# A change to a kernel

A Trainium2 kernel in raw Bass. Each change is traced through the code before it is run; then its result is given, and at the end why.

## The inputs

From the reference program:

~~~python
kernel_name = 'mk_conv_attn_hybrid_d2_conv_nchw128_r2_a4537f'
~~~

The reference program's inputs, by name, type and shape:

~~~text
x: float32 [4, 64, 32, 32]
L0_conv_ln1_w: float32 [64]
L0_conv_ln1_b: float32 [64]
L0_conv_qkv_w: float32 [192, 64]
L0_conv_proj_w: float32 [64, 64]
L0_conv_proj_b: float32 [64]
L0_conv_ln2_w: float32 [64]
L0_conv_ln2_b: float32 [64]
L0_conv_fc1_w: float32 [128, 64]
L0_conv_fc1_b: float32 [128]
L0_conv_fc2_w: float32 [64, 128]
L0_conv_fc2_b: float32 [64]
L1_attn_Wq: float32 [512, 64]
L1_attn_Wk: float32 [512, 64]
L1_attn_Wv: float32 [512, 64]
L1_attn_Wu: float32 [64, 512]
L1_attn_bu: float32 [64]
L1_ffn_W: float32 [64, 64]
L1_ffn_V: float32 [64, 64]
L1_ffn_gamma: float32 [64]
L1_ffn_beta: float32 [64]
~~~

## The kernel

This version passes the check below. Parts that the changes do not touch are left out, as marked.

~~~python
from contextlib import ExitStack
import concourse.bass as bass
from concourse import mybir
F32 = mybir.dt.float32
BF16 = mybir.dt.bfloat16
I32 = mybir.dt.int32
ALU = mybir.AluOpType
ACT = mybir.ActivationFunctionType
AX_X = mybir.AxisListType.X
P = 128
B, C, N = 4, 64, 1024
HALF = N // 2
H0 = 4
HD = C // H0
HP = P // H0
KT = N // P
PARTS = 3
RUNS = (((0, 0), (1, 1)), ((0, 1), (0, 2)), ((1, 0), (2, 0)))
TERMS = sum(len(r) for r in RUNS)
KQ = TERMS * HD
PART_OF_ROW = tuple(sum((tuple(term[q] for term in r) for r in RUNS), ()) for q in range(2))
QT = KT // 2
ROWS = H0 * QT
PIECES = ROWS * 2
UNITS = KT * 2
H1 = 8
W = 32
TQ = 4
TG = HALF // TQ
NG = P // (H1 * TQ)
GU = TG // NG
GK = W + TQ
BLOCKS = HALF // W
BK = 2 * W
BQ = H1 * W
PAD = W - 1
XW = HALF + W
WX_PARTS = B + 1
STAGES = 4
TOKS = 2
PAIRS = BLOCKS // 2
PPS = PAIRS // STAGES
PPT = PAIRS // TOKS
UPS = GU // STAGES
UPB = UPS // 2
RC = HALF // STAGES
GSEL = 2
UPG = GU // GSEL
UQ = NG * TQ
M1_ROWS = GSEL * PARTS * UPG
MASKED = -1e30
L = 8
CH = HALF // L
RUNNERS = 2
BR = B // RUNNERS
COLS = BR * CH
FIRSTS = (6, 0, 0)
WARM = sum(L - first for first in FIRSTS[:-1])
ALL_PASSES = 2 * CH
START_TOL = 2.0 ** -18
GRAM_LIMIT = 4.0
VECTORS = ["ln1_w", "ln1_b", "proj_b", "ln2_w", "ln2_b", "fc1_b", "fc2_b", "attn_b", "gamma", "beta"]
FIRST = {"mean_c": P, "center": P, "vectors": len(VECTORS), "eye": C, "wq": P, "wk": P, "wv": P}
REST = {"ident": P, "mean_all": P, "shift_half": P, "den_select": P, "window_mask": UPB * 2 * GK + P,
        "block_ones": C, "unit_tokens": P, "part_scale": 4, "wproj": C, "wproj_c": P, "wfc1": 2 * P, "wfc2": C, "w_in": P, "v_rec": P}
EARLY = {"w1q": H1 * C, "w1k": H1 * C, "w1v": H1 * C, "w1u": H1 * C, "unit_select": UPG * P}
def layernorm_stages(b, which, i=0):
    return [(n, b, which, i) for n in ("ln_mean", "ln_square", "ln_var", "ln_scale")]
def project_stages(b):
    return [*layernorm_stages(b, 1), ("project", b), ("split", b), ("project_v", b)]
def max_stages(b, half, units, done=0):
    pieces = [("max_piece", b, half, i) for i in range(done, PIECES)]
    per = -(-len(pieces) // (units - 1))
    out = [pieces[i * per:(i + 1) * per] for i in range(units - 1)]
    return out + [[("max_neg", b, half), ("max_rows", b, half), ("max_parts", b, half)]]
def mlp_stages(b):
    return [("den", b), ("den_exp", b), ("o_norm", b, 0), ("o_norm", b, 1), ("proj", b), *layernorm_stages(b, 2), ("fc1", b), ("fc2", b)]
# ... lines 78 to 91 left out
UNIFY_CUT = 3
MAX_UNITS = 7
VALUES_AFTER = 4
MAX_EARLY = 4
FIRST_GAP = 3
COST = {"scores": 1.71, "values": 1.77, "max_piece": 0.62}
def unify_parts(b):
    return 2 if b == B - 1 else 1
def out_stages(b, i):
    return [*layernorm_stages(b, 4, i), ("wx", b, i)]
# ... lines 102 to 118 left out
        first = unify[0] + out_stages(b, 0)
        out[at:] = merged(out[at:], first)
    return out + unify[-1]
def rest_stages(b):
    return [*mlp_stages(b), *layernorm_stages(b, 3), *window_stages(b), *out_stages(b, 0)]
def attend_stages(b):
    out = []
    for half in range(2):
# ... lines 127 to 139 left out
ROOM = {"ln_mean": 4.11, "ln_square": 1.1, "ln_var": 2.94, "ln_scale": 1.52, "den": 1.74, "den_exp": 0.55,
# ... lines 141 to 143 left out
LAST_CUT = 1
RELAY_AT = 3
# ... lines 146 to 153 left out
        first = project_stages(b + 1) if b < B - 1 else []
# ... lines 155 to 170 left out
def build(nc, a, out):
    with ExitStack() as ctx:
        def sb(name, shape, dt=F32):
            return ctx.enter_context(nc.sbuf_tensor(name, shape, dt))
        def sem(name):
            return ctx.enter_context(nc.semaphore(name))
        pack = {n: sb("s_" + n, [P, sum(cols.values())]) for n, cols in (("first", FIRST), ("rest", REST))}
        zs = sb("zs", [P, TG * H1 * TQ])
        pack["early"] = zs[:, 0:sum(EARLY.values())]
        t = {}
        for which, cols in (("first", FIRST), ("rest", REST), ("early", EARLY)):
            at = 0
            for n, width in cols.items():
                t[n] = pack[which][:, at:at + width]
                at += width
# ... lines 186 to 188 left out
        t["wfc1"] = t["wfc1"].rearrange("p (a m) -> p a m", a=2)
        t["unit_select"] = t["unit_select"][0:M1_ROWS + UQ, :].rearrange("p (u m) -> p u m", u=UPG)
        eps = sb("eps", [P, 1])
        unit_sel = sb("unit_sel", [M1_ROWS + UQ, UPG, P], BF16)
        win_mask = sb("win_mask", [TQ, UPB * 2 * GK + P], BF16)
        abd = sb("abd", [P, H1, P])
# ... lines 195 to 197 left out
        X = sb("X", [P, B, HALF])
# ... lines 199 to 212 left out
        QX = [x[0:KQ + PARTS, :, :, :] for x in QX_all]
        KX = [x[0:KQ + PARTS, :, :, :] for x in KX_all]
        VT = [sb(f"VT{i}", [P, KT, H0, HP]) for i in range(2)]
# ... lines 216 to 225 left out
        rstep = sb("rstep", [P, 2, HALF])
        o_norm = sb("o_norm", [P, 2, HALF])
        x1 = sb("x1", [P, HALF])
        hid = o_norm
        x2s = [sb(f"x2_{i}", [P, HALF]) for i in range(2)]
        idle = [x[:, :, :, :].rearrange("p a h n -> p (a h n)").bitcast(F32) for x in (QX_all[B % 2], KX_all[B % 2])]
        last_rlog, last_rden = (idle[0][:, i * 2 * HALF:(i + 1) * 2 * HALF].rearrange("p (a n) -> p a n", a=2) for i in range(2))
        last_rstep = idle[1][:, 0:2 * HALF].rearrange("p (a n) -> p a n", a=2)
        last_ln = {n: idle[i // 2][:, i % 2 * HALF + (i // 2) * 2 * HALF:][:, 0:HALF]
                   for i, n in enumerate(("ln_d", "ln_q", "ln_l", "ln_r"))}
        xh = sb("xh", [P, HALF])
        xp = sb("xp", [P, XW])
        xn = xp[:, PAD:PAD + HALF]
        xbd16 = sb("xbd16", [P, 2, XW], BF16)
        z = sb("z", [P, BLOCKS, H1, W])
        z16 = zs[:, 0:TG * H1 * TQ // 2].bitcast(BF16).rearrange("p (t h q) -> p t h q", h=H1, q=TQ)
        y1 = zs[:, :].rearrange("p (h n) -> p h n", h=H1)
        x_tok = sb("x_tok", [P, PAIRS, P])
        sel = z[:, :, :, :].rearrange("p i h q -> p (i h q)").bitcast(BF16)[:, 0:2 * PARTS * TERMS * C]
        sel = sel.rearrange("p (q r t m) -> p q r t m", q=2, r=PARTS, t=TERMS)
        neg_m1 = sb("neg_m1", [P, GSEL, PARTS, 2 * UPG])
        m1_hi = sb("m1_hi", [PARTS * 2 * UPG, GSEL, P], BF16)
        m1_rest = sb("m1_rest", [PARTS * 2 * UPG, GSEL, P])
        m1_mid = sb("m1_mid", [PARTS * 2 * UPG, GSEL, P], BF16)
        m1_part = sb("m1_part", [M1_ROWS + UQ, GSEL, P], BF16)
        p1 = sb("p1", [P, 2, 2, PPS * BQ])
        x3 = sb("x3", [P, B, HALF])
        wx = sb("wx", [P, L, B, CH])
        ys = probs[:, 0, :, :].rearrange("p a n -> p (a n)").rearrange("p (s b c) -> p s b c", s=L, b=B)
        y0 = sb("y0", [P, B, CH])
        y0n, ydiff = (x[:, 0:B * CH].rearrange("p (b c) -> p b c", b=B) for x in (ln_q, ln_l))
        stat = sb("stat", [P, 16])
        bn_parts = sb("bn_parts", [P, WX_PARTS, 6])
        flag = sb("flag", [1, 2], I32)
        res = probs[:, 1, :, :]
        T = ctx.enter_context(nc.psum_tensor("T", [P, 3, 512], F32))
        O = ctx.enter_context(nc.psum_tensor("O", [P, 512], F32))
        R = ctx.enter_context(nc.psum_tensor("R", [P, 4, 512], F32))
        scratch = nc.dram_tensor("qk_scratch", [B, 2, 2, PARTS, HD, H0, HALF], BF16, kind="Internal").ap()
        names = """x0_in first_in x_in rest_in early_in fills pool_fills unit_sel_done abd_mm gbd_mm abd_done
            ln_ctr ln_sq ln_var ln_log ln_rstd ln_norm
            bias_mm bias_done fold_mm fold_done qk_mm v_mm qk_hi qk_rst qk_mid qk_lo qk_dram qk_in v_copied
            max_mm max_red negmax negmax_t mx_h mx_r mx_m mx_done shift_in
            st_mm exp_done pv_mm o_copied den_mm den_log rden_done den_prod rden_new o_normed proj_mm x1_done
            fc1_mm gelu_done fc2_mm x2_done
            xp_pad xbd_cast z_mm z_copied z_cast tok_mm tok_copied
            sel_zero sel_done lay_mm lay_in lay_in2
            sw_mm sw_max m1_rep m1_t m1_h m1_r m1_m m1_done
            s1_mm p1_exp den1_mm den1_log rden1_done pv1_mm y1_done fin_mm x3_even x3_done
            wx_mm wx_copied bn_part bn_own bn_mm bn_mean bn_shift bn_sq bn_var bn_log bn_rstd bn_a bn_b bn_done
            gram_mm gram_sum gram_share ydiff_m pre_mm y_done ends_mm y0_moved y0_done ydiff_a ydiff_b
            dmax_t flag_a flag_b xpre_mm xy_done xends_mm xy0_done res_done xres_done out_done""".split()
        g = {n: sem(n) for n in names}
        def half_rows(h):
            return slice(h * C, (h + 1) * C)
        def qk_rows(q, half):
            return half_rows(q ^ half)
        def bias_bank(half):
            return (R[:, 3, :], O[:, :])[half]
        timeline = order_of_stages()
        lns = [a for name, *a in timeline if name == "ln_mean"]
        def ln_no(b, which, i=0):
            return lns.index([b, which, i])
        def ln_cols(b, which, i):
            r0, r1 = unify_rounds(b, i) if which == 4 else (0, STAGES)
            return slice(r0 * RC, r1 * RC)
        def ln_in(b, which, i):
            return {1: X[:, b, :], 2: x1[:, :], 3: x2s[b % 2][:, :], 4: x3[:, b, :]}[which][:, ln_cols(b, which, i)]
        def apart(b, which=2):
            return b == B - 1 and which in (2, 3)
        def ln_bufs(b, which, i=0):
            return {n: x[:, ln_cols(b, which, i)] for n, x in (last_ln if apart(b, which) else own_ln).items()}
        def ln_bank(b, which, i, k):
            if apart(b, which):
                bank = T[:, k, :]
            elif which == 4 and i + 1 < unify_parts(b):
                bank = R[:, 3 - k, :]
            elif which == 4 and b == B - 1:
                bank = T[:, k, :]
            else:
                bank = R[:, k, :]
            return bank[:, ln_cols(b, which, i)]
        def chunks(b, i):
            c = ln_cols(b, 4, i)
            return slice(c.start // L, c.stop // L)
        def wx_bank(b, i):
            return R[:, 2 if i + 1 < unify_parts(b) else 1, :][:, ln_cols(b, 4, i)]
        def ln_dst(b, which, i=0):
            if which < 3:
                return x_ln[:, :]
            if which == 3:
                return xn
            return ln_bufs(b, which, i)["ln_d"] if (b, which) == (B - 2, 4) else xh[:, ln_cols(b, which, i)]
        def pair(b):
            return T[:, 0:2, :] if apart(b) else R[:, 0:2, :]
        def single(b):
            return T[:, 2, :] if apart(b) else R[:, 0, :]
        LAID = 4 * H0 - 1
        QK_READS = sum(len(r) // len({term[q] for term in r}) for r in RUNS for q in range(2))
        def laid(h, n):
            return 4 * h + n
        def lay_bank(q, half):
            return (R[:, half, :] if q else (R[:, 2, :], O[:, :])[half])
        def v_bank(b):
            return R[:, 2 if b < 2 else 0, :]
        def recip_bufs(b):
            return (last_rlog, last_rden, last_rstep) if apart(b) else (rlog[:, :, :], rden[:, :, :], rstep[:, :, :])
        def unify_rounds(b, i):
            return (0, STAGES) if unify_parts(b) == 1 else ((0, UNIFY_CUT), (UNIFY_CUT, STAGES))[i]
        def ring_count(name, b, *rest):
            if name == "scores":
                return "exp_done", (b * UNITS + rest[0]) * H0 + rest[1] + 1
            if name == "max_piece":
                return "max_red", (2 * b + rest[0]) * PIECES + rest[1] + 1
            return "mx_r", 2 * b + rest[0] + 1
        banks = [T[:, 0, :], T[:, 1, :], T[:, 2, :], R[:, 3, :], R[:, 0, :], R[:, 1, :], R[:, 2, :]]
        OWN, LENT = (0, 1, 2), (3, 6)
        ring, ring_free, lent_free, norm_free = {}, {}, {}, []
        def plan_ring():
            shared, owner, turn = (*OWN, 3), {}, {}
            for at, (name, b, *rest) in enumerate((*a, None)[:max(2, len(a))] for a in timeline):
                item = (name, b, *rest)
                if item == ("project_v", 1):
# ... lines 349 to 364 left out
        plan_ring()
        def unify_bank(b, i, odd):
            return R[:, (2 if i + 1 < unify_parts(b) else 0) + odd, :]
        def s1_bank(b, r):
            return T[:, 0:2, :] if b == B - 1 and r % 2 else R[:, 2:4, :]
        def den1_bank(b, r):
            return R[:, 0:2, :]
        def pv1_bank(b, r):
            return [T[:, 2, :], O[:, :]] if b == B - 1 else [R[:, 0, :], R[:, 1, :]]
        def win_bank(b, r):
            return R[:, 2:4, :] if b == B - 1 and r % 2 == 0 else R[:, 0:2, :]
        def z_banks(b):
            return 4 if b == B - 1 else 2
        def rden1(b, r):
            return last_rden if b == B - 1 and r % 2 else rden[:, :, :]
        def rnn_bank(step, i):
            bank = (T[:, 0, :], T[:, 1, :], T[:, 2, :], R[:, 3, :])[2 * i + step % 2]
            return bank[:, 0:COLS].rearrange("p (b c) -> p b c", b=BR)
        own_ln = {"ln_d": ln_d[:, :], "ln_q": ln_q[:, :], "ln_l": ln_l[:, :], "ln_r": ln_r[:, :]}
        def run(stages):
            for name, *args in timeline:
                if name in stages:
                    stages[name](*args)
        block = ctx.enter_context(nc.Block())
        @block.sync
        def _(sp):
            def load_x(b0, b1, signal):
                for half in range(2):
                    sp.dma_start(X[half_rows(half), b0:b1, :],
                                 a["x"][b0:b1, :, half * HALF:(half + 1) * HALF].rearrange("b c n -> c b n")).then_inc(g[signal], 16)
            load_x(0, 1, "x0_in")
            sp.dma_start(pack["first"][:], a["first"]).then_inc(g["first_in"], 16)
            sp.dma_start(pack["early"], a["early"]).then_inc(g["early_in"], 16)
            sp.dma_start(pack["rest"][:], a["rest"]).then_inc(g["rest_in"], 16)
# ... lines 399 to 421 left out
            def shift_rows(b, half):
                sp.wait_ge(g["mx_done"], 2 * b + half + 1)
                for p in range(PARTS):
                    sp.dma_start(QX[b % 2][KQ + p:KQ + p + 1, half, :, :].rearrange("o h (t n) -> o (h t) n", n=P),
                                 mx_part[p * ROWS:(p + 1) * ROWS, :]).then_inc(g["shift_in"], 16)
            run({"split": relayout, "max_parts": shift_rows})
            def store():
                for half in range(2):
                    sp.dma_start(out[:, :, half * HALF:(half + 1) * HALF].rearrange("b c n -> c b n"),
                                 res[half_rows(half), :, :]).then_inc(g["out_done"], 16)
            sp.wait_ge(g["res_done"], 1)
            store()
# ... lines 434 to 456 left out
        def _(pe):
            mm = nc.tensor.matmul
            def keep_clock(n, src=zeros16, bank=T[:, 2, :]):
                for _ in range(n):
                    mm(bank, src[:, 0:P], src[:, 0:512], start=True, stop=True)
# ... lines 462 to 480 left out
            def ln_var(b, which, i):
                if which == 1 and b < 1:
                    keep_clock(5)
                if b == B - 1 and which in (3, 4) and i + 1 == (unify_parts(b) if which == 4 else 1):
                    keep_clock(5, ones16)
                pe.wait_ge(g["ln_sq"], ln_no(b, which, i) + 1)
                mm(ln_bank(b, which, i, 1), t["mean_c"], ln_bufs(b, which, i)["ln_q"], start=True, stop=True).then_inc(g["ln_var"], 1)
# ... lines 488 to 501 left out
            def project_v(b):
                if b == 1:
                    pe.wait_ge(g["abd_done"], 4)
                elif b >= 2:
                    pe.wait_ge(g["qk_rst"], 2 * b + 1)
                for j in range(QT):
                    last = mm(v_bank(b)[:, j * P:(j + 1) * P], x_ln[:, j * P:(j + 1) * P], t["wv"], start=True, stop=True)
                last.then_inc(g["v_mm"], 1)
# ... lines 510 to 548 left out
            def max_rows(b, half):
                pe.wait_ge(g["negmax"], 2 * b + half + 1)
                free = ring_free["max_rows", b, half]
                if free:
                    pe.wait_ge(g[free[0]], free[1])
                mm(ring["max_rows", b, half][0:PARTS * ROWS, 0:P], neg_max[:], t["ident"],
                   start=True, stop=True).then_inc(g["negmax_t"], 1)
            def scores(b, u, h):
                half, j = divmod(u, KT)
                if j == 0 and h == 0:
                    pe.wait_ge(g["shift_in"], 16 * PARTS * (2 * b + half + 1))
                free = ring_free["scores", b, u, h]
                if free:
                    pe.wait_ge(g[free[0]], free[1])
                mm(ring["scores", b, u, h], KX[b % 2][:, j // QT, h, j % QT * P:(j % QT + 1) * P], QX[b % 2][:, half, h, :],
                   start=True, stop=True).then_inc(g["st_mm"], 1)
# ... lines 565 to 578 left out
            def den(b):
                pe.wait_ge(g["o_copied"], 2 * (b + 1))
                if b + 2 < B:
                    pe.wait_ge(g["qk_rst"], 2 * (b + 3))
                    pe.wait_ge(g["v_copied"], b + 3)
                elif not apart(b):
                    pe.wait_ge(g["wx_copied"], b)
                for half in range(2):
                    last = mm(pair(b)[:, half, :], t["den_select"], o_sb[:, half, :], start=True, stop=True)
                last.then_inc(g["den_mm"], 1)
            def proj(b):
                for half in range(2):
                    pe.wait_ge(g["o_normed"], 2 * b + half + 1)
                    last = mm(single(b)[half_rows(half), :], t["wproj"], o_norm[:, half, :], start=True, stop=True)
                last.then_inc(g["proj_mm"], 1)
            def fc1(b):
                pe.wait_ge(g["ln_norm"], ln_no(b, 2) + 1)
                for half in range(2):
                    last = mm(pair(b)[:, half, :], t["wfc1"][half_rows(half), half, :], x_ln[half_rows(half), :], start=True, stop=True)
                last.then_inc(g["fc1_mm"], 1)
            def fc2(b):
                pe.wait_ge(g["gelu_done"], b + 1)
                for half in range(2):
                    last = mm(single(b)[half_rows(half), :], t["wfc2"], hid[:, half, :], start=True, stop=True)
                last.then_inc(g["fc2_mm"], 1)
            def keys(b):
                if b == B - 1:
                    keep_clock(3, ones16)
            def queries(b, h):
                if h == 0:
                    pe.wait_ge(g["ln_norm"], ln_no(b, 3) + 1)
                    if b == B - 1:
                        pe.wait_ge(g["wx_copied"], b)
                if h >= z_banks(b):
                    pe.wait_ge(g["z_copied"], b * H1 + h - z_banks(b) + 1)
                mm(R[:, h % z_banks(b), :], abd[:, h, :], xn, start=True, stop=True).then_inc(g["z_mm"], 1)
            def tokens(b, r):
                pe.wait_ge(g["z_copied"], b * H1 + H1 - z_banks(b) + 1 + r)
                if r == 0:
                    pe.wait_ge(g["xp_pad"], b + 1)
                for k in range(PPT):
                    i = r * PPT + k
                    for odd in range(2):
                        last = mm(R[half_rows(odd), r, k * P:(k + 1) * P], xp[:, (2 * i + odd) * W:(2 * i + odd) * W + BK], t["ident"],
                                  start=True, stop=True)
                last.then_inc(g["tok_mm"], 1)
            def windows(b, r):
                if r == 0:
                    pe.wait_ge(g["xbd_cast"], b + 1)
                    pe.wait_ge(g["z_cast"], H1 * (b + 1))
                if b < B - 1:
                    pe.wait_ge(*((g["sw_max"], b * STAGES + r) if r else (g["tok_copied"], (b + 1) * TOKS)))
                elif r == 1:
                    pe.wait_ge(g["tok_copied"], (b + 1) * TOKS)
                elif r:
                    pe.wait_ge(g["sw_max"], b * STAGES + r - 1)
                for k in range(2):
                    bank = win_bank(b, r)[:, k, :]
                    mm(bank[:, 0:UPB * 2 * GK], win_mask[:, UPB * 2 * GK:], win_mask[:, 0:UPB * 2 * GK], start=True, stop=False)
                    for i in range(UPB):
                        for gi in range(NG):
                            tg = ((r * 2 + k) * UPB + i) * NG + gi
                            last = mm(bank[gi * 32:(gi + 1) * 32, i * 2 * GK:(i + 1) * 2 * GK], z16[:, tg, :, :],
                                      xbd16[:, :, tg * TQ:tg * TQ + GK], start=False, stop=(i == UPB - 1))
                last.then_inc(g["sw_mm"], 1)
            def win_rows(b):
                if b == B - 1:
                    keep_clock(12, ones16)
                pe.wait_ge(g["m1_rep"], b + 1)
                by_head = t["ident"].rearrange("p (g h q) -> p h g q", g=NG, h=H1)
                for gs in range(GSEL):
                    last = mm(R[0:M1_ROWS, 0, gs * P:(gs + 1) * P], neg_m1[:, gs, :, :], by_head, start=True, stop=True)
                last.then_inc(g["m1_t"], 1)
            def blk_scores(b, r):
# ... lines 653 to 655 left out
                        keep_clock(7, ones16)
                    pe.wait_ge(g["m1_done"], b + 1)
                    for free in lent_free[b]:
                        pe.wait_ge(g[free[0]], free[1])
                elif b + 1 < B:
                    pe.wait_ge(g["p1_exp"], n)
                elif r >= 2:
                    pe.wait_ge(g["p1_exp"], n - 1)
                s1 = s1_bank(b, r)
                for half in range(2):
                    for k in range(PPS):
                        i = r * PPS + k
                        by_head = s1[:, half, k * BQ:(k + 1) * BQ].rearrange("p (h q) -> p h q", h=H1)
                        for uu in range(2):
                            mm(by_head[:, :, uu * UQ:(uu + 1) * UQ], unit_sel[:, (i % 4) * 4 + uu * 2 + half, :], m1_part[:, i // 4, :],
                               start=(k == 0 and uu == 0), stop=False)
                for k in range(PPS):
                    for odd in range(2):
                        i = 2 * (r * PPS + k) + odd
                        for half in range(2):
                            last = mm(s1[half_rows(odd), half, k * BQ:(k + 1) * BQ], xp[half_rows(half), i * W:i * W + BK],
                                      z[half_rows(half), i, :, :], start=False, stop=(k + 1 == PPS))
                last.then_inc(g["s1_mm"], 1)
            def blk_den(b, r):
                n = b * STAGES + r
                pe.wait_ge(g["p1_exp"], n + 1)
                if b == B - 1 and r:
                    pe.wait_ge(g["den1_log"], n)
                elif r:
                    pe.wait_ge(g["y1_done"], n)
                for half in range(2):
                    for odd in range(2):
                        last = mm(den1_bank(b, r)[half_rows(half), odd, :], t["block_ones"][half_rows(odd), :], p1[half_rows(odd), r % 2, half, :],
                                  start=True, stop=True)
                last.then_inc(g["den1_mm"], 1)
            def blk_pv(b, r):
                n = b * STAGES + r
                if b < B - 1:
                    pe.wait_ge(g["den1_log"], n + 1)
                elif r:
                    pe.wait_ge(g["y1_done"], n)
                for k in range(PPS):
                    for half in range(2):
                        for odd in range(2):
                            last = mm(pv1_bank(b, r)[odd][half_rows(half), k * BQ:(k + 1) * BQ],
                                      x_tok[half_rows(odd), r * PPS + k, half_rows(half)],
                                      p1[half_rows(odd), r % 2, half, k * BQ:(k + 1) * BQ], start=True, stop=True)
                last.then_inc(g["pv1_mm"], 1)
            def unify(b, h0, i):
                r0, r1 = unify_rounds(b, i)
                if h0 == 0:
                    pe.wait_ge(g["y1_done"], b * STAGES + r1)
                for odd in range(2):
                    for half in range(2):
                        last = mm(unify_bank(b, i, odd)[half_rows(odd ^ half), r0 * RC:r1 * RC], gbd[half_rows(half), h0 + odd, half_rows(half)],
                                  y1[half_rows(half), h0 + odd, r0 * RC:r1 * RC], start=(h0 == 0), stop=(h0 + 2 == H1))
                if h0 + 2 == H1:
                    last.then_inc(g["fin_mm"], 1)
            def wx_(b, i):
                if i == 1:
                    keep_clock(7, ones16)
                pe.wait_ge(g["ln_norm"], ln_no(b, 4, i) + 1)
                mm(wx_bank(b, i), t["w_in"], ln_dst(b, 4, i), start=True, stop=True).then_inc(g["wx_mm"], 1)
            def products():
# ... lines 720 to 725 left out
                for h in range(H1):
                    for half in range(2):
                        last = mm(R[half_rows(half), 2, h * C:(h + 1) * C],
                                  t["w1q"][:, h, :], t["w1k"][:, h, :], start=True, stop=True)
                last.then_inc(g["abd_mm"], 1)
                for h in range(H1):
                    for half in range(2):
                        last = mm(O[half_rows(half), h * C:(h + 1) * C],
                                  t["w1v"][:, h, :], t["w1u"][:, h, :], start=True, stop=True)
                last.then_inc(g["gbd_mm"], 1)
# ... lines 736 to 752 left out
            pe.wait_ge(g["bn_done"], 1)
            def rnn_step(step, first, i, done, at):
                n = at + (step - first) * RUNNERS + i
                bank = rnn_bank(step, i)
                prev = ys[:, step - 1] if step > first else y0
                mm(bank, t["ident"], wx[:, step, i * BR:(i + 1) * BR, :], start=True, stop=False)
                if step > first:
                    pe.wait_ge(done, n - RUNNERS + 1)
                return mm(bank, t["v_rec"], prev[:, i * BR:(i + 1) * BR, :], start=False, stop=True)
            at = 0
            for ps, first in enumerate(FIRSTS):
# ... lines 764 to 767 left out
                for step in range(first, L):
                    for i in range(RUNNERS):
                        rnn_step(step, first, i, g["y_done"], at).then_inc(g["pre_mm"], 1)
                at += (L - first) * RUNNERS
                pe.wait_ge(g["y_done"], at)
                mm(R[:, 0, 0:B], t["shift_half"], ys[:, L - 1, :, CH - 1], start=True, stop=True).then_inc(g["ends_mm"], 1)
            pe.wait_ge(g["ydiff_b"], 1)
            mm(R[0:1, 1, 0:P], stat[:, 12:13], t["ident"], start=True, stop=True).then_inc(g["dmax_t"], 1)
            pe.wait_ge(g["flag_b"], 1)
            moved = pe.value_load(flag[0:1, 0:1])
# ... lines 778 to 786 left out
        def _(act):
            A = nc.scalar.activation
            def ln_square(b, which, i):
                act.wait_ge(g["ln_ctr"], ln_no(b, which, i) + 1)
                A(ln_bufs(b, which, i)["ln_q"], ln_bank(b, which, i, 0), ACT.Square).then_inc(g["ln_sq"], 1)
            def ln_var(b, which, i):
                buf = ln_bufs(b, which, i)
                act.wait_ge(g["ln_var"], ln_no(b, which, i) + 1)
                A(buf["ln_l"], ln_bank(b, which, i, 1), ACT.Ln, bias=eps[:, 0:1]).then_inc(g["ln_log"], 1)
                act.wait_ge(g["ln_log"], ln_no(b, which, i) + 1)
                A(buf["ln_r"], buf["ln_l"], ACT.Exp, scale=-0.5).then_inc(g["ln_rstd"], 1)
            def project(b):
                if b == 1:
                    act.wait_ge(g["lay_mm"], 4 * H0)
                elif b:
                    act.wait_ge(g["qk_dram"], 64 * (b - 1))
                else:
                    act.wait_ge(g["bias_done"], 2)
                for half in range(2):
                    act.wait_ge(g["qk_mm"], 2 * b + half + 1)
                    A(hi_rows[:, half, :], R[:, half, :], ACT.Identity, bias=qk_bias[:, half:half + 1]).then_inc(g["qk_hi"], 1)
            def project_v(b):
                act.wait_ge(g["v_mm"], b + 1)
                if b >= 2:
                    act.wait_ge(g["pv_mm"], UNITS * (b - 1))
                for half in range(2):
                    last = A(VT[b % 2][:, half * QT:(half + 1) * QT, :, 0:HD],
                             v_bank(b).rearrange("p (j a h d) -> p a j h d", j=QT, a=2, h=H0)[:, half], ACT.Copy)
                last.then_inc(g["v_copied"], 1)
            def relay(b, h):
                for n, (q, half) in enumerate(((1, 0), (1, 1), (0, 0), (0, 1))):
                    if h or n != 1:
                        act.wait_ge(g["lay_mm"], 4 * h + n + 1)
                        A((QX, KX)[q][0][0:KQ, half, h, :], lay_bank(q, half)[0:KQ, :], ACT.Copy).then_inc(g["lay_in"], 1)
            def scores(b, u, h):
                n = b * UNITS + u
                if n >= 2 and h == 0:
                    act.wait_ge(g["pv_mm"], n - 1)
                act.wait_ge(g["st_mm"], H0 * n + h + 1)
                A(probs[:, u % 2, h, :], ring["scores", b, u, h], ACT.Exp, scale=HD ** -0.5).then_inc(g["exp_done"], 1)
            def den(b):
                act.wait_ge(g["den_mm"], b + 1)
                A(recip_bufs(b)[0], pair(b), ACT.Ln).then_inc(g["den_log"], 1)
            def den_exp(b):
                act.wait_ge(g["den_log"], b + 1)
                A(recip_bufs(b)[1], recip_bufs(b)[0], ACT.Exp, scale=-1.0).then_inc(g["rden_done"], 1)
            def fc1(b):
                act.wait_ge(g["fc1_mm"], b + 1)
                A(hid[:, :, :], pair(b), ACT.Gelu, bias=fc1_bias[:, 0:1]).then_inc(g["gelu_done"], 1)
                nc.scalar.preload_act_table_set("natural_log_exp_and_others")
            def queries(b, h):
                act.wait_ge(g["z_mm"], b * H1 + h + 1)
                A(z[:, :, h, :], R[:, h % z_banks(b), :].rearrange("p (i q) -> p i q", q=W), ACT.Copy).then_inc(g["z_copied"], 1)
            def blk_scores(b, r):
                n = b * STAGES + r
                act.wait_ge(g["s1_mm"], n + 1)
                if n >= 2:
                    act.wait_ge(g["pv1_mm"], n - 1)
                A(p1[:, r % 2, :, :], s1_bank(b, r), ACT.Exp).then_inc(g["p1_exp"], 1)
            def blk_den(b, r):
                n = b * STAGES + r
                act.wait_ge(g["den1_mm"], n + 1)
                if r and b == B - 1:
                    act.wait_ge(g["rden1_done"], n)
                A(rlog[:, :, :], den1_bank(b, r), ACT.Ln).then_inc(g["den1_log"], 1)
                act.wait_ge(g["den1_log"], n + 1)
                if r >= 2 or (r and b + 1 < B):
                    act.wait_ge(g["y1_done"], n - (b == B - 1))
                A(rden1(b, r), rlog[:, :, :], ACT.Exp, scale=-1.0).then_inc(g["rden1_done"], 1)
            def wx_(b, i):
                act.wait_ge(g["wx_mm"], b + 1 + i)
                A(wx[:, :, b, chunks(b, i)], wx_bank(b, i).rearrange("p (c s) -> p s c", s=L), ACT.Copy).then_inc(g["wx_copied"], 1)
# ... lines 859 to 890 left out
            def states(step, i):
                return A(ys[:, step, i * BR:(i + 1) * BR, :], rnn_bank(step, i), ACT.Sigmoid)
# ... lines 893 to 905 left out
        def _(dve):
            TT, TS, STT = nc.vector.tensor_tensor, nc.vector.tensor_scalar, nc.vector.scalar_tensor_tensor
            def masks():
                dve.wait_ge(g["early_in"], 16)
                dve.wait_ge(g["rest_in"], 16)
                nc.vector.tensor_copy(win_mask[:], t["window_mask"][0:TQ, :])
                for gs in range(GSEL):
                    nc.vector.tensor_copy(m1_part[M1_ROWS:M1_ROWS + UQ, gs, :], t["unit_tokens"][M1_ROWS:M1_ROWS + UQ, :])
                nc.vector.tensor_copy(unit_sel[:], t["unit_select"]).then_inc(g["unit_sel_done"], 1)
            def ln_scale(b, which, i):
                buf = ln_bufs(b, which, i)
                dve.wait_ge(g["ln_rstd"], ln_no(b, which, i) + 1)
                if which == 3 and b:
                    dve.wait_ge(g["s1_mm"], STAGES * b)
                dst, centered = ln_dst(b, which, i), ln_bank(b, which, i, 0)
                if which < 3:
                    last = STT(dst, centered, v[f"ln{which}_w"], buf["ln_r"], ALU.mult, ALU.mult)
                else:
                    last = TT(dst, centered, buf["ln_r"], ALU.mult)
                last.then_inc(g["ln_norm"], 1)
            def project(b):
                if b:
                    dve.wait_ge(g["qk_lo"], b)
                else:
                    for half in range(2):
                        dve.wait_ge(g["bias_mm"], half + 1)
                        nc.vector.tensor_copy(qk_bias[:, half:half + 1], bias_bank(half)[:, 0:1]).then_inc(g["bias_done"], 1)
                    dve.wait_ge(g["bias_done"], 2)
                for half in range(2):
                    dve.wait_ge(g["qk_hi"], 2 * b + half + 1)
                    STT(qk_rest[:, half, :], R[:, half, :], qk_bias[:, half:half + 1], hi_rows[:, half, :], ALU.add, ALU.subtract).then_inc(g["qk_rst"], 1)
            def split(b):
                for half in range(2):
                    dve.wait_ge(g["qk_rst"], 2 * b + half + 1)
                    nc.vector.tensor_copy(mid_rows[:, half, :], qk_rest[:, half, :]).then_inc(g["qk_mid"], 1)
                for half in range(2):
                    dve.wait_ge(g["qk_mid"], 2 * b + half + 1)
                    last = TT(lo_rows[:, half, :], qk_rest[:, half, :], mid_rows[:, half, :], ALU.subtract)
                last.then_inc(g["qk_lo"], 1)
            def relay(b, h):
                if h == 0:
                    dve.wait_ge(g["lay_mm"], 2)
                    nc.vector.tensor_copy(KX[0][0:KQ, 1, 0, :], lay_bank(1, 1)[0:KQ, :]).then_inc(g["lay_in2"], 1)
            def max_piece(b, half, i):
                row, kh = divmod(i, 2)
                n = (2 * b + half) * PIECES + i
                dve.wait_ge(g["max_mm"], n + 1)
                nc.vector.tensor_reduce(part_max[:, row, kh:kh + 1], ring["max_piece", b, half, i], AX_X, ALU.max).then_inc(g["max_red"], 1)
            def max_neg(b, half):
                dve.wait_ge(g["max_red"], (2 * b + half + 1) * PIECES)
                for p in range(PARTS):
                    last = nc.vector.tensor_reduce(neg_max[:, p, :], part_max[:, :, :], AX_X, ALU.max, negate=True)
                last.then_inc(g["negmax"], 1)
            def max_rows(b, half):
                hn = 2 * b + half
                dve.wait_ge(g["negmax_t"], hn + 1)
                rows = ring["max_rows", b, half][0:PARTS * ROWS, 0:P]
                nc.vector.tensor_copy(mx_hi[:], rows).then_inc(g["mx_h"], 1)
                dve.wait_ge(g["mx_h"], hn + 1)
                STT(mx_rest[:], mx_hi[:], t["part_scale"][0:PARTS * ROWS, 2:3], rows, ALU.mult, ALU.add).then_inc(g["mx_r"], 1)
            def max_parts(b, half):
                hn = 2 * b + half
                dve.wait_ge(g["mx_r"], hn + 1)
                nc.vector.tensor_copy(mx_mid[:], mx_rest[:]).then_inc(g["mx_m"], 1)
                dve.wait_ge(g["mx_m"], hn + 1)
                if hn:
                    dve.wait_ge(g["shift_in"], 16 * PARTS * hn)
                STT(mx_part[:], mx_mid[:], t["part_scale"][0:PARTS * ROWS, 3:4], mx_rest[:], ALU.mult, ALU.add).then_inc(g["mx_done"], 1)
            def values(b, u):
                half, j = divmod(u, KT)
                if j < KT - 1:
                    return
                dve.wait_ge(g["pv_mm"], b * UNITS + u + 1)
                if b:
                    dve.wait_ge(g["o_normed"], 2 * b)
                nc.vector.tensor_copy(o_sb[:, half, :], O[:]).then_inc(g["o_copied"], 1)
            def o_norm_(b, half):
                if half == 0:
                    dve.wait_ge(g["rden_done"], b + 1)
                n = 2 * b + half + 1
                _, first, step = (x[:, half, :] for x in recip_bufs(b))
                TT(step, pair(b)[:, half, :], first, ALU.mult).then_inc(g["den_prod"], 1)
                dve.wait_ge(g["den_prod"], n)
                STT(step, step, 2.0, first, ALU.subtract, ALU.mult, reverse0=True).then_inc(g["rden_new"], 1)
                dve.wait_ge(g["rden_new"], n)
                TT(o_norm[:, half, :], o_sb[:, half, :], step, ALU.mult).then_inc(g["o_normed"], 1)
            def proj(b):
                dve.wait_ge(g["proj_mm"], b + 1)
                if b == 0:
                    dve.wait_ge(g["fold_done"], 3)
                STT(x1[:], single(b), proj_bias[:], X[:, b, :], ALU.add, ALU.add).then_inc(g["x1_done"], 1)
            def fc2(b):
                dve.wait_ge(g["fc2_mm"], b + 1)
                STT(x2s[b % 2][:], single(b), v["fc2_b"], x1[:], ALU.add, ALU.add).then_inc(g["x2_done"], 1)
            def keys(b):
                dve.wait_ge(g["ln_norm"], ln_no(b, 3) + 1)
                nc.vector.tensor_copy(xp[C:P, 0:PAD], xp[0:C, HALF:HALF + PAD]).then_inc(g["xp_pad"], 1)
            def round_keys(b):
                dve.wait_ge(g["xp_pad"], b + 1)
                for half in range(2):
                    last = nc.vector.tensor_copy(xbd16[half_rows(half), half, :], xp[half_rows(half), :])
                last.then_inc(g["xbd_cast"], 1)
            def round_query(b, h):
                dve.wait_ge(g["z_copied"], b * H1 + h + 1)
                if b and h == 0:
                    dve.wait_ge(g["fin_mm"], b)
                nc.vector.tensor_copy(z16[:, :, h, :].rearrange("p (i t) q -> p i t q", i=BLOCKS),
                                      z[:, :, h, :].rearrange("p i (t q) -> p i t q", q=TQ)).then_inc(g["z_cast"], 1)
            def tokens(b, r):
                dve.wait_ge(g["tok_mm"], b * TOKS + r + 1)
                nc.vector.tensor_copy(x_tok[:, r * PPT:(r + 1) * PPT, :],
                                      R[:, r, :].rearrange("p (k m) -> p k m", m=P)).then_inc(g["tok_copied"], 1)
            def win_max(b, r):
                dve.wait_ge(g["sw_mm"], b * STAGES + r + 1)
                slots = neg_m1[:, r * GSEL // STAGES, 0, :].rearrange("p (r k s) -> p r k s", k=2, s=2 * UPB)[:, r % (STAGES // GSEL)]
                nc.vector.tensor_reduce(slots, win_bank(b, r)[:, :, 0:UPB * 2 * GK].rearrange("p k (s n) -> p k s n", n=GK), AX_X, ALU.max,
                                        negate=True).then_inc(g["sw_max"], 1)
                if r + 1 < STAGES:
                    return
                dve.wait_ge(g["sw_max"], STAGES * (b + 1))
                nc.vector.tensor_copy(neg_m1[:, :, 1, :], neg_m1[:, :, 0, :])
                nc.vector.tensor_copy(neg_m1[:, :, 2, :], neg_m1[:, :, 0, :]).then_inc(g["m1_rep"], 1)
            rows1 = slice(0, PARTS * 2 * UPG)
            def win_rows(b):
                dve.wait_ge(g["m1_t"], b + 1)
                ps = R[rows1, 0, 0:GSEL * P].rearrange("p (g n) -> p g n", g=GSEL)
                nc.vector.tensor_copy(m1_hi[:], ps).then_inc(g["m1_h"], 1)
                dve.wait_ge(g["m1_h"], b + 1)
                STT(m1_rest[:], m1_hi[:], t["part_scale"][rows1, 0:1], ps, ALU.mult, ALU.add).then_inc(g["m1_r"], 1)
            def win_parts(b):
                dve.wait_ge(g["m1_r"], b + 1)
                nc.vector.tensor_copy(m1_mid[:], m1_rest[:]).then_inc(g["m1_m"], 1)
                dve.wait_ge(g["m1_m"], b + 1)
                STT(m1_part[rows1, :, :], m1_mid[:], t["part_scale"][rows1, 1:2], m1_rest[:], ALU.mult, ALU.add).then_inc(g["m1_done"], 1)
            def blk_out(b, r):
                n = b * STAGES + r
                dve.wait_ge(g["rden1_done"], n + 1)
                dve.wait_ge(g["pv1_mm"], n + 1)
                for odd in range(2):
                    cols = y1[:, :, r * RC:(r + 1) * RC].rearrange("p h (k a q) -> p k a h q", k=PPS, a=2)[:, :, odd]
                    last = TT(cols, pv1_bank(b, r)[odd].rearrange("p (k h q) -> p k h q", k=PPS, h=H1),
                              rden1(b, r)[:, odd, :].rearrange("p (k h q) -> p k h q", k=PPS, h=H1), ALU.mult)
                last.then_inc(g["y1_done"], 1)
            def wx_part(b, i):
                dve.wait_ge(g["wx_copied"], b + 1 + i)
                nc.vector.bn_stats(bn_parts[:, b + i, :], wx[:, :, b, chunks(b, i)]).then_inc(g["bn_part"], 1)
            def unify(b, h0, i):
                if h0 + 2 < H1:
                    return
                r0, r1 = unify_rounds(b, i)
                dve.wait_ge(g["fin_mm"], b + 1 + i)
                cols = slice(r0 * RC, r1 * RC)
                STT(x3[:, b, cols], unify_bank(b, i, 0)[:, cols], v["attn_b"], x2s[b % 2][:, cols], ALU.add, ALU.add).then_inc(g["x3_even"], 1)
                dve.wait_ge(g["x3_even"], b + i + 1)
                for half in range(2):
                    rows = half_rows(half)
                    last = TT(x3[rows, b, cols], x3[rows, b, cols], unify_bank(b, i, 1)[half_rows(1 - half), cols], ALU.add)
                last.then_inc(g["x3_done"], 1)
            nc.vector.memset(abd[:], 0.0).then_inc(g["fills"], 1)
# ... lines 1065 to 1075 left out
            TT(stat[:, 3:4], R[:, 0, 0:1], stat[:, 0:1], ALU.subtract).then_inc(g["bn_shift"], 1)
            TS(stat[:, 5:6], R[:, 0, 0:1], -1.0, None, ALU.mult).then_inc(g["bn_mean"], 1)
            dve.wait_ge(g["bn_shift"], 1)
            TT(stat[:, 4:5], stat[:, 3:4], stat[:, 3:4], ALU.mult).then_inc(g["bn_sq"], 1)
# ... lines 1080 to 1089 left out
            def result(step):
                return TT(res[:].rearrange("p b (c s) -> p b c s", s=L)[:, :, :, step], ys[:, step],
                          x3[:].rearrange("p b (c s) -> p b c s", s=L)[:, :, :, step], ALU.add)
            def new_starts(dst, last_sem):
                nc.vector.tensor_copy(dst[:, :, 1:CH], ys[:, L - 1, :, 0:CH - 1])
                nc.vector.tensor_copy(dst[:, :, 0], R[:, 0, 0:B]).then_inc(last_sem, 1)
            dve.wait_ge(g["gram_mm"], 1)
            nc.vector.tensor_reduce(stat[:, 11:12], R[:, 2, 0:P], AX_X, ALU.add, apply_absolute_value=True).then_inc(g["gram_sum"], 1)
            dve.wait_ge(g["gram_sum"], 1)
            TS(stat[:, 14:15], stat[:, 11:12], 1.0 / GRAM_LIMIT, None, ALU.mult).then_inc(g["gram_share"], 1)
            for ps in range(1, len(FIRSTS)):
                dve.wait_ge(g["ends_mm"], ps)
# ... lines 1102 to 1117 left out
            dve.wait_ge(g["flag_a"], 1)
            TS(flag[0:1, 0:1], stat[0:1, 13:14], 1.0, None, ALU.is_gt)
            nc.vector.tensor_copy(y0[:], y0n[:]).then_inc(g["flag_b"], 1)
            dve.wait_ge(g["flag_b"], 1)
# ... lines 1122 to 1130 left out
def kernel(**inputs):
# ... lines 1132 to 1136 left out
    def both(m):
        o = np.zeros((2 * m.shape[0], 2 * m.shape[1]), m.dtype)
        o[:m.shape[0], :m.shape[1]] = m
        o[m.shape[0]:, m.shape[1]:] = m
        return o
    def twice(x):
        return np.concatenate([x, x])
    pp = np.arange(P)
    arr = {"ident": np.eye(P, dtype=f)}
    arr["eye"] = np.tile(np.eye(C, dtype=f), (2, 1))
    arr["mean_c"] = both(np.full((C, C), 1.0 / C, f))
    arr["center"] = np.eye(P, dtype=f) - arr["mean_c"]
    arr["mean_all"] = (pp[:, None] % C == pp[None] % C).astype(f) / f(2)
    arr["shift_half"] = (pp[:, None] + C == pp[None]).astype(f)
    arr["den_select"] = (pp[:, None] == pp[None] // HP * HP + HD).astype(f)
    k = np.arange(GK)
    arr["window_mask"] = np.zeros((TQ, UPB * 2 * GK + P), f)
    for q in range(TQ):
        arr["window_mask"][q, :UPB * 2 * GK] = np.tile(np.where((k >= q) & (k - q < W), 0.0, MASKED), UPB * 2)
        arr["window_mask"][q, UPB * 2 * GK:] = pp % TQ == q
    arr["unit_tokens"] = np.zeros((M1_ROWS + UQ, P), f)
    arr["unit_tokens"][M1_ROWS:] = pp[None] % UQ == np.arange(UQ)[:, None]
    arr["unit_select"] = np.zeros((M1_ROWS + UQ, UPG, P), f)
    row = np.arange(M1_ROWS) % (2 * UPG)
    odd, key = pp // BK, pp % BK
    for pair in range(UPG // 4):
        for uu in range(2):
            for half in range(2):
                e = pair * 4 + uu * 2 + half
                arr["unit_select"][:M1_ROWS, e] = (row[:, None] % 2 == half) & (row[:, None] // 2 == pair * 4 + 2 * odd[None] + uu)
                q = uu * UQ + np.arange(UQ)[:, None]
                arr["unit_select"][M1_ROWS:, e] = np.where((key[None] >= q) & (key[None] - q < W), 0.0, MASKED)
    arr["block_ones"] = np.ones((P, C), f)
    arr["part_scale"] = np.stack([-(pp >= r).astype(f) for r in (2 * UPG, 4 * UPG, ROWS, 2 * ROWS)], 1)
    arr["x"] = np.ascontiguousarray(g["x"].reshape(B, C, N))
    wqkv = g["L0_conv_qkv_w"]
    turned = [wqkv[i * C:(i + 1) * C].reshape(H0, HD, C).transpose(1, 0, 2).reshape(C, C) for i in range(2)]
    arr["wq"], arr["wk"], arr["wv"] = both(turned[0].T), both(turned[1].T), both(wqkv[2 * C:].T)
    wp = np.zeros((P, C), f)
    for h in range(H0):
        wp[h * HP:h * HP + HD] = g["L0_conv_proj_w"].T[h * HD:(h + 1) * HD]
    arr["wproj"] = wp
    arr["wproj_c"] = both(g["L0_conv_proj_w"].T)
    w1 = np.zeros((P, 2, P), f)
    for half in range(2):
        w1[half * C:(half + 1) * C, half] = g["L0_conv_fc1_w"].T
    arr["wfc1"] = w1
    arr["wfc2"] = np.ascontiguousarray(g["L0_conv_fc2_w"].T)
    def padded(m):
        return np.concatenate([m, np.zeros_like(m)])
    for n, w in (("w1q", "L1_attn_Wq"), ("w1k", "L1_attn_Wk"), ("w1v", "L1_attn_Wv")):
        arr[n] = padded(np.ascontiguousarray(g[w].reshape(H1, C, C).transpose(1, 0, 2)))
    arr["w1u"] = padded(np.ascontiguousarray(g["L1_attn_Wu"].T.reshape(H1, C, C).transpose(1, 0, 2)))
    arr["w_in"] = both(g["L1_ffn_W"].T)
    arr["v_rec"] = both(g["L1_ffn_V"].T)
    vecs = {"ln1_w": "L0_conv_ln1_w", "ln1_b": "L0_conv_ln1_b", "proj_b": "L0_conv_proj_b", "ln2_w": "L0_conv_ln2_w",
            "ln2_b": "L0_conv_ln2_b", "fc2_b": "L0_conv_fc2_b", "attn_b": "L1_attn_bu", "gamma": "L1_ffn_gamma",
            "beta": "L1_ffn_beta"}
    arr["vectors"] = np.stack([g["L0_conv_fc1_b"] if n == "fc1_b" else twice(g[vecs[n]]) for n in VECTORS], 1)
    nc = bacc.Bacc("TRN2", target_bir_lowering=False, num_devices=1)
    arrays, aps = {"x": arr["x"]}, {}
    for which, cols in (("first", FIRST), ("rest", REST), ("early", EARLY)):
        arrays[which] = np.zeros((P, sum(cols.values())), f)
        at = 0
        for n, width in cols.items():
            arrays[which][:arr[n].shape[0], at:at + width] = arr[n].reshape(arr[n].shape[0], width)
            at += width
    for n in arrays:
        aps[n] = nc.dram_tensor(n, arrays[n].shape, mybir.dt.from_np(arrays[n].dtype), kind="ExternalInput").ap()
    out = nc.dram_tensor("result", (B, C, N), F32, kind="ExternalOutput").ap()
# ... lines 1207 to 1210 left out
~~~

## The check

Each version is built for the chip and then run in the instruction-level simulator with its race detector on. The run must end, and the outputs must be finite and agree with the reference within bounds. A version can fail by a data race, a semaphore race, a deadlock, NaN or inf, wrong values, a read of memory that it has not written, or a refusal by the build. The simulator fills memory that was never written with NaN and refuses most reads of bytes that still belong to an earlier tile.

## Change 1, to the kernel above

~~~diff
--- before.py
+++ after.py
@@ -278,6 +278,8 @@
         g = {n: sem(n) for n in names}
         def half_rows(h):
             return slice(h * C, (h + 1) * C)
+        def block_of(pair, odd):
+            return pair // 2 * 4 + pair % 2 + 2 * odd
         def qk_rows(q, half):
             return half_rows(q ^ half)
         def bias_bank(half):
@@ -617,10 +619,8 @@
                 if r == 0:
                     pe.wait_ge(g["xp_pad"], b + 1)
                 for k in range(PPT):
-                    i = r * PPT + k
-                    for odd in range(2):
-                        last = mm(R[half_rows(odd), r, k * P:(k + 1) * P], xp[:, (2 * i + odd) * W:(2 * i + odd) * W + BK], t["ident"],
-                                  start=True, stop=True)
+                    first = block_of(r * PPT + k, 0) * W
+                    last = nc.tensor.transpose(R[:, r, k * P:(k + 1) * P], xp[:, first:first + P], t["ident"])
                 last.then_inc(g["tok_mm"], 1)
             def windows(b, r):
                 if r == 0:
@@ -671,7 +671,7 @@
                                start=(k == 0 and uu == 0), stop=False)
                 for k in range(PPS):
                     for odd in range(2):
-                        i = 2 * (r * PPS + k) + odd
+                        i = block_of(r * PPS + k, odd)
                         for half in range(2):
                             last = mm(s1[half_rows(odd), half, k * BQ:(k + 1) * BQ], xp[half_rows(half), i * W:i * W + BK],
                                       z[half_rows(half), i, :, :], start=False, stop=(k + 1 == PPS))
@@ -1042,7 +1042,7 @@
                 dve.wait_ge(g["rden1_done"], n + 1)
                 dve.wait_ge(g["pv1_mm"], n + 1)
                 for odd in range(2):
-                    cols = y1[:, :, r * RC:(r + 1) * RC].rearrange("p h (k a q) -> p k a h q", k=PPS, a=2)[:, :, odd]
+                    cols = y1[:, :, r * RC:(r + 1) * RC].rearrange("p h (a k q) -> p k a h q", k=PPS, a=2)[:, :, odd]
                     last = TT(cols, pv1_bank(b, r)[odd].rearrange("p (k h q) -> p k h q", k=PPS, h=H1),
                               rden1(b, r)[:, odd, :].rearrange("p (k h q) -> p k h q", k=PPS, h=H1), ALU.mult)
                 last.then_inc(g["y1_done"], 1)
@@ -1163,7 +1163,7 @@
         for uu in range(2):
             for half in range(2):
                 e = pair * 4 + uu * 2 + half
-                arr["unit_select"][:M1_ROWS, e] = (row[:, None] % 2 == half) & (row[:, None] // 2 == pair * 4 + 2 * odd[None] + uu)
+                arr["unit_select"][:M1_ROWS, e] = (row[:, None] % 2 == half) & (row[:, None] // 2 == pair // 2 * 8 + pair % 2 * 2 + 4 * odd[None] + uu)
                 q = uu * UQ + np.arange(UQ)[:, None]
                 arr["unit_select"][M1_ROWS:, e] = np.where((key[None] >= q) & (key[None] - q < W), 0.0, MASKED)
     arr["block_ones"] = np.ones((P, C), f)
~~~

### Trace

1. The hunks, in order.
 - (a) `block_of(pair, odd)` is added: pure index arithmetic.
 - (b) PE `tokens`: two 64-column `mm` calls per pair become one `nc.tensor.transpose` into `R[:, r, k*P:(k+1)*P]`, reading `xp[:, first:first+P]` and `ident`; `tok_mm` is unchanged.
 - (c) PE `blk_scores`: the block index into `xp` and `z` becomes `block_of(...)`.
 - (d) DVE `blk_out`: the `y1` column view changes from `(k a q)` to `(a k q)`.
 - (e) Host `unit_select`: the row match uses a new unit number.

2. Constants: HALF=512, W=32, BLOCKS=16, PAIRS=8, STAGES=4, PPS=2, PPT=4, RC=128, BK=64, BQ=256, GSEL=2, UPG=16, UQ=16, XW=544. `block_of` gives pair 0 → 0,2; pair 1 → 1,3; pair 2 → 4,6; pair 3 → 5,7; pair 7 → 13,15. All 16 blocks occur exactly once. Stage r holds pairs 2r and 2r+1, that is blocks 4r to 4r+3, the same set as before the change.

3. Name check. The parameter `pair` of `block_of` shadows the later function `pair(b)` only inside `block_of`. `first` is local to `tokens`, so the later `for ps, first in enumerate(FIRSTS)` in the enclosing function is untouched. `block_of` is defined in `build` before the engine closures that call it. The host loop's `pair` is its own integer and calls nothing. Names resolve.

4. Does one 128-column transpose carry both blocks of a pair? `first = block_of(r*PPT+k, 0)*W`. For pair 0, columns 0..127: output rows 0..63 are tokens 0..63, the keys of block 0 (start 0, BK=64), and rows 64..127 are tokens 64..127, the keys of block 2 (start 64). For pair 3, block 5, the start is 160: rows 64..127 begin at 224 = 7*32, block 7. For pair 7, the start is 416 and the end is 544 = XW, in bounds. The two blocks are spaced by exactly BK, which is what makes the single read work.

5. Does the transpose touch `xp` bytes that nobody wrote? The old code for block 15 read columns 480..543 on all 128 partitions, and block 0 read columns 0..63; the union was 0..543. The new union is also 0..543. Within that, `ln_scale` writes 31..542 through `xn`, and `keys` writes `xp[C:P, 0:PAD]`. The filler of `xp[0:C, 0:PAD]` and of column 543 is not among the printed lines, but the set of bytes read is identical, with the same `xp_pad` wait at r == 0 before both trips. No new byte enters.

6. Is the transpose legal? Input `xp` is fp32, the identity is fp32 [128,128], and the output is a [128,128] fp32 slice of a PSUM bank, 512 bytes per partition at k*512, so k=3 ends at 2048, inside one bank. The Trainium skill's PSUM page states that a transpose writes the input dtype uncast, which agrees with fp32 here, and its pairing hazard applies to 1- and 2-byte elements only. Operand order is output, input, identity. Start partitions are 0 on all sides, so the tile is the full array.

7. Bits and zero regions in R banks 0 and 1: could the four transposes in a bank spoil one another? Clearing affects bits, not data, and nothing accumulates among them, so k=0's values survive k=1's write. The next PE users of these banks open with start=True: `windows` issues `mm(bank[:, 0:UPB*2*GK], ..., start=True)`, and `win_rows` and `blk_den` also use start=True. No accumulation inherits a transpose's bit.

8. Ordering of `tokens`. For b<3, z_banks=2: r=0 waits for z_copied ≥ 8b+7, the drain of head 6 from bank 0; r=1 waits for 8b+8, head 7 from bank 1. For b=3, z_banks=4: r=0 waits for 8b+5 (head 4, bank 0), r=1 for 8b+6 (head 5, bank 1). The increment sits on the last transpose of the trip, k=3. The PE skill page says matmuls complete in program order, and a transpose is a MATMUL with transpose mode on, so `tok_mm` covers k=0..2. DVE then copies `R[:, r, :]` after tok_mm ≥ 2b+r+1. Count per trip stays 1.

9. `blk_scores` against `x_tok`. Part of this function is left out (its opening lines), but the changed loop is printed. Row half `odd`, column group k gets keys `xp[.., i*32 : i*32+64]` and queries `z[.., i]` with i=block_of(2r+k, odd). First trip r=0,k=0: blocks 0 and 2. Middle r=2,k=1: pair 5, blocks 9 and 11. Last r=3,k=1: blocks 13 and 15, key columns 416..479 and 480..543. `blk_pv` multiplies `x_tok[half_rows(odd), r*PPS+k, ..]` by `p1[half_rows(odd), ..]`; by step 4 those token rows belong to the same block. `z` dim 1 has size 16, so index 15 fits. Matched.

10. Do the subtracted maxima follow the new order? `unit_sel[:, (i%4)*4+uu*2+half]` and `m1_part[:, i//4]` still use the pair number. Units are in natural order: tg=((r*2+k)*UPB+i)*NG+gi, so unit = tg//4 covers 16 queries, two per block, 16 units per group. The needed local unit is block_of(pair, odd)*2+uu = pair//2*8 + pair%2*2 + 4*odd + uu, exactly the new host expression. Pair 1, odd 1, uu 1: 0+2+4+1=7, block 3's second unit. Pair 3, odd 1: 8+2+4=14, block 7. For group 1, pairs 4..7 give blocks 8+block_of(p), so the group split i//4 holds. The window mask rows depend on key and q relative to the block and need no change.

11. `blk_out`: 128 columns as a*64+k*32+q; with a=odd, k: local block 2*odd+k. `block_of(2r+k, odd)` = 4r+k+2*odd. Equal. After the rearrangement and `[:, :, odd]` the shape is [p,2,8,32], the same as the PSUM input and `rden1`. The columns written per stage are still r*128..r*128+127 over both `odd`, so `unify`, which reads `r0*RC:r1*RC` after y1_done, sees finished natural-order columns, including the cut at round 3.

12. Weighing. Five places encode the pair order (tokens, scores, maxima selection, output columns, group index) and each agrees with `block_of`. No wait or increment went away with the removed loop. The riskiest new access is the transpose read of 128 columns of `xp`; its bound closes at 416+128=544 and its data order by `pe.wait_ge(g["xp_pad"], b + 1)`. A residual doubt remains over the builder's acceptance of the fp32 transpose. The forecast is that the version passes.

Verdict before the run: it passes the check (chance of passing: 93 in 100).

### Result

The version passed the check.

## Why change 1 passed

A near version was refused by the build:

~~~text
AssertionError: matmul: the stationary operand (lhsT) lowers to [[544, 128], [32, 2], [1, 64]], which must be a [K, M] pattern with exactly one free dimension (got 3 dims including the partition dim); slice or rearrange lhsT so its free dims merge (the compiler back end: "RHS AP can only have one free dimension")
  line 459, in build: @block.tensor
  line 743, in _: run({"products": products, "ln_mean": ln_mean, "ln_var": ln_var, "project": project, "project_v": project_v,
  line 390, in run: stages[name](*args)
  line 624, in tokens: last = nc.tensor.transpose(R[:, r, k * P:(k + 1) * P], pair_keys(i), t["ident"])
~~~

From that version to this one:

~~~diff
--- before.py
+++ after.py
@@ -242,7 +242,4 @@
         y1 = zs[:, :].rearrange("p (h n) -> p h n", h=H1)
         x_tok = sb("x_tok", [P, PAIRS, P])
-        def pair_keys(i):
-            first = xp[:, 2 * i * W:2 * i * W + BK]
-            return bass.AP(first.tensor, first.offset, [first.ap[0], [W, 2], [1, BK]])
         sel = z[:, :, :, :].rearrange("p i h q -> p (i h q)").bitcast(BF16)[:, 0:2 * PARTS * TERMS * C]
         sel = sel.rearrange("p (q r t m) -> p q r t m", q=2, r=PARTS, t=TERMS)
@@ -282,4 +279,6 @@
         def half_rows(h):
             return slice(h * C, (h + 1) * C)
+        def block_of(pair, odd):
+            return pair // 2 * 4 + pair % 2 + 2 * odd
         def qk_rows(q, half):
             return half_rows(q ^ half)
@@ -621,6 +620,6 @@
                     pe.wait_ge(g["xp_pad"], b + 1)
                 for k in range(PPT):
-                    i = r * PPT + k
-                    last = nc.tensor.transpose(R[:, r, k * P:(k + 1) * P], pair_keys(i), t["ident"])
+                    first = block_of(r * PPT + k, 0) * W
+                    last = nc.tensor.transpose(R[:, r, k * P:(k + 1) * P], xp[:, first:first + P], t["ident"])
                 last.then_inc(g["tok_mm"], 1)
             def windows(b, r):
@@ -673,5 +672,5 @@
                 for k in range(PPS):
                     for odd in range(2):
-                        i = 2 * (r * PPS + k) + odd
+                        i = block_of(r * PPS + k, odd)
                         for half in range(2):
                             last = mm(s1[half_rows(odd), half, k * BQ:(k + 1) * BQ], xp[half_rows(half), i * W:i * W + BK],
@@ -1044,5 +1043,5 @@
                 dve.wait_ge(g["pv1_mm"], n + 1)
                 for odd in range(2):
-                    cols = y1[:, :, r * RC:(r + 1) * RC].rearrange("p h (k a q) -> p k a h q", k=PPS, a=2)[:, :, odd]
+                    cols = y1[:, :, r * RC:(r + 1) * RC].rearrange("p h (a k q) -> p k a h q", k=PPS, a=2)[:, :, odd]
                     last = TT(cols, pv1_bank(b, r)[odd].rearrange("p (k h q) -> p k h q", k=PPS, h=H1),
                               rden1(b, r)[:, odd, :].rearrange("p (k h q) -> p k h q", k=PPS, h=H1), ALU.mult)
@@ -1165,5 +1164,5 @@
             for half in range(2):
                 e = pair * 4 + uu * 2 + half
-                arr["unit_select"][:M1_ROWS, e] = (row[:, None] % 2 == half) & (row[:, None] // 2 == pair * 4 + 2 * odd[None] + uu)
+                arr["unit_select"][:M1_ROWS, e] = (row[:, None] % 2 == half) & (row[:, None] // 2 == pair // 2 * 8 + pair % 2 * 2 + 4 * odd[None] + uu)
                 q = uu * UQ + np.arange(UQ)[:, None]
                 arr["unit_select"][M1_ROWS:, e] = np.where((key[None] >= q) & (key[None] - q < W), 0.0, MASKED)
~~~

The easiest place to break was the operand of `nc.tensor.transpose`. The near version kept pair i as blocks 2i and 2i+1, whose 64-column key windows start only W=32 apart and overlap. `pair_keys` therefore lowered to `[[544, 128], [32, 2], [1, 64]]`. The build refused it because, in the message's words, the stationary operand must have "exactly one free dimension". That rule comes from the message.

`block_of` pairs blocks two apart, so the second window starts 2*32 = 64 = BK after the first. Both windows then form one run, `xp[:, first:first + P]`, with a single free dimension. The last pair reads 416..543, ending at XW=544.

The renumbering holds because every user of the pair order follows it. `i = block_of(r * PPS + k, odd)` picks keys and queries of the same blocks that `x_tok` holds. `(a k q)` places output at local block 2*odd+k. `pair // 2 * 8 + pair % 2 * 2 + 4 * odd[None] + uu` equals 2*block_of+uu within a group of 16 units. Each stage still holds blocks 4r..4r+3, so the `unify` column ranges are unchanged. The near message shows only the refused operand; no run shows a missed renumbering.

On a chip. No chip run of this version is shown, and a pass in the simulator leaves that open.

The trace in hindsight. The forecast was right. Step 4 decided it: windows "spaced by exactly BK" make one contiguous 128-column read, and recounting pairs 0, 3 and 7 gives starts 0, 160 and 416. Steps 9 to 11 close the renumbering in scores, maxima and output columns. In step 10 "8+block_of(p)" holds only with p counted within the group, 0 to 3; with the pair number itself, `block_of` already gives blocks 8 to 15 for pairs 4 to 7. Step 6 checked dtype, bank and partitions but did not name the one-free-dimension rule that refused the near version; step 4's contiguity satisfies it. The pass settles the doubt in step 12 over "the builder's acceptance of the fp32 transpose". Step 9 rested partly on the left-out opening of `blk_scores`, and step 5 on a left-out filler of `xp[0:C, 0:PAD]` and column 543, covered by the same bytes being read before.

To carry over. When two matmuls over overlapping windows are fused into one transpose, check that the stationary operand's free dims merge into one; if blocks are re-paired to achieve that, check each user of the pair order, host tables and output views included.
